# Reordering of the per-unit work on GpSimd, ScalarE and VectorE at unit boundaries: softmax normalisation, chunk turning, low-part subtractions and reloads

A Trainium2 kernel in raw Bass, reviewed for correctness before it was run.

## The reference

~~~python
import numpy as np
import jax
import jax.numpy as jnp
def _softmax(x, axis=-1):
    return jax.nn.softmax(x, axis=axis)
def _gelu(x):
    return jax.nn.gelu(x, approximate=True)
def _silu(x):
    return jax.nn.silu(x)
def _sigmoid(x):
    return jax.nn.sigmoid(x)
def _layernorm(x, axis=-1, eps=1e-05):
    m = jnp.mean(x, axis=axis, keepdims=True)
    v = jnp.var(x, axis=axis, keepdims=True)
    return (x - m) / jnp.sqrt(v + eps)
def _scatter_add(tgt, idx, src, axis=0):
    return tgt.at[idx].add(src)
def _segment_sum(src, seg, n):
    return jax.ops.segment_sum(src, seg, n)
kernel_name = 'mk_seq_preln_d1_jaxref_r8_61decb'
def setup_inputs(seed: int=0):
    np.random.seed(seed)
    _w = jnp.asarray
    def _L0_attn_setup():
        import jax, jax.numpy as jnp
        import numpy as np
        import math
        NH, NKV, D = (32, 8, 128)
        def _alibi_slopes(n):
            cp2 = 2 ** math.floor(math.log2(n))
            base = 2.0 ** (-8.0 / cp2)
            slopes = base ** np.arange(1, cp2 + 1, dtype=np.float32)
            if cp2 != n:
                extra_base = 2.0 ** (-4.0 / cp2)
                extra = extra_base ** np.arange(1, 1 + 2 * (n - cp2), 2, dtype=np.float32)
                slopes = np.concatenate([slopes, extra])
            return slopes.astype(np.float32)
        key = jax.random.key(seed)
        k1, k2, k3 = jax.random.split(key, 3)
        B, S, H = (4, 128, 512)
        qkv_out = NH * D + 2 * NKV * D
        return {'hidden_states': jax.random.normal(k1, (B, S, H), jnp.float32) * 0.02, 'w_qkv': jax.random.normal(k2, (H, qkv_out), jnp.float32) * 0.02, 'w_o': jax.random.normal(k3, (NH * D, H), jnp.float32) * 0.02}
    _L0_attn_in = _L0_attn_setup()
    def _L0_ffn_setup():
        import jax, jax.numpy as jnp
        import numpy as np
        IN_F = 512
        OUT_F = 512
        N_CLUSTERS = 64
        THRESHOLD = 0.01
        TEMPERATURE = 0.1
        BATCH, SEQ = (4, 256)
        key = jax.random.key(seed)
        k1, k2, k3, k4, k5 = jax.random.split(key, 5)
        s = 1.0 / np.sqrt(IN_F)
        return {'input': jax.random.normal(k1, (BATCH, SEQ, IN_F), dtype=jnp.float32), 'weight': jax.random.normal(k2, (OUT_F, IN_F), dtype=jnp.float32) * s, 'bias': jax.random.uniform(k3, (OUT_F,), dtype=jnp.float32, minval=-s, maxval=s), 'centroids': jax.random.normal(k4, (N_CLUSTERS, IN_F), dtype=jnp.float32) * s, 'assignments': jax.random.randint(k5, (OUT_F,), 0, N_CLUSTERS, dtype=jnp.int32)}
    _L0_ffn_in = _L0_ffn_setup()
    _d = {'L0_attn_hidden_states': _L0_attn_in['hidden_states'], 'L0_attn_w_qkv': _L0_attn_in['w_qkv'], 'L0_attn_w_o': _L0_attn_in['w_o'], 'L0_ffn_weight': _L0_ffn_in['weight'], 'L0_ffn_bias': _L0_ffn_in['bias'], 'L0_ffn_centroids': _L0_ffn_in['centroids'], 'L0_ffn_assignments': _L0_ffn_in['assignments']}
    _x0 = _d['L0_attn_hidden_states']
    _d['L0_attn_hidden_states'] = jax.random.normal(jax.random.fold_in(jax.random.key(seed), 1), (8, 256, 512), dtype=_x0.dtype)
    del _x0
    return _d
def reference(L0_attn_hidden_states, L0_attn_w_qkv, L0_attn_w_o, L0_ffn_weight, L0_ffn_bias, L0_ffn_centroids, L0_ffn_assignments):
    def _L0_attn_ref(hidden_states, w_qkv, w_o):
        import jax, jax.numpy as jnp
        import numpy as np
        import math
        NH, NKV, D = (32, 8, 128)
        def _alibi_slopes(n):
            cp2 = 2 ** math.floor(math.log2(n))
            base = 2.0 ** (-8.0 / cp2)
            slopes = base ** np.arange(1, cp2 + 1, dtype=np.float32)
            if cp2 != n:
                extra_base = 2.0 ** (-4.0 / cp2)
                extra = extra_base ** np.arange(1, 1 + 2 * (n - cp2), 2, dtype=np.float32)
                slopes = np.concatenate([slopes, extra])
            return slopes.astype(np.float32)
        B, S, H = hidden_states.shape
        G = NH // NKV
        scale = D ** (-0.5)
        qkv = hidden_states @ w_qkv
        q = qkv[..., :NH * D].reshape(B, S, NKV, G, D)
        k = qkv[..., NH * D:NH * D + NKV * D].reshape(B, S, NKV, D)
        v = qkv[..., NH * D + NKV * D:].reshape(B, S, NKV, D)
        scores = jnp.einsum('bqhgd,bkhd->bhgqk', q, k) * scale
        slopes = jnp.asarray(_alibi_slopes(NH)).reshape(NKV, G)
        pos = jnp.arange(S)
        rel = pos[:, None] - pos[None, :]
        sqrt_dist = jnp.sqrt(jnp.maximum(rel, 0).astype(jnp.float32))
        bias = -slopes[:, :, None, None] * sqrt_dist
        bias = jnp.where(rel[None, None] >= 0, bias, -jnp.inf)
        attn = jax.nn.softmax(scores + bias[None], axis=-1)
        out = jnp.einsum('bhgqk,bkhd->bqhgd', attn, v).reshape(B, S, NH * D)
        return out @ w_o
    def _L0_ffn_ref(input, weight, bias, centroids, assignments):
        import jax, jax.numpy as jnp
        import numpy as np
        IN_F = 512
        OUT_F = 512
        N_CLUSTERS = 64
        THRESHOLD = 0.01
        TEMPERATURE = 0.1
        BATCH, SEQ = (4, 256)
        shape = input.shape
        x = input.reshape(-1, shape[-1])
        dots = jax.nn.softmax(x @ centroids.T / TEMPERATURE, axis=-1)
        hits = dots > THRESHOLD
        query_sel = jnp.any(hits, axis=1)
        cluster_sel = jnp.any(hits, axis=0)
        row_sel = cluster_sel[assignments]
        dense = x @ weight.T + bias
        out = jnp.where(query_sel[:, None] & row_sel[None, :], dense, jnp.zeros((), dense.dtype))
        return out.reshape(*shape[:-1], -1)
    x = L0_attn_hidden_states
    x = x + _L0_attn_ref(_layernorm(x, axis=-1), L0_attn_w_qkv, L0_attn_w_o)
    x = x + _L0_ffn_ref(_layernorm(x, axis=-1), L0_ffn_weight, L0_ffn_bias, L0_ffn_centroids, L0_ffn_assignments)
    return x
_drawn_inputs = setup_inputs
def setup_inputs(seed=0):
    import zlib
    import numpy as np
    out = dict(_drawn_inputs(seed))
    spreads = {}
    factors = {'L0_ffn_bias': 3.354}
    for name, (base, spread) in spreads.items():
        noise = np.random.default_rng([zlib.crc32(name.encode()), seed]).standard_normal(out[name].shape)
        drawn = base * np.exp(spread * noise) if base else spread * noise
        out[name] = jnp.asarray(drawn.astype(out[name].dtype))
    for name, factor in factors.items():
        out[name] = (out[name] * factor).astype(out[name].dtype)
    return out
~~~

## The kernel before

This version passed the check below.

Parts that the change does not touch are left out, as marked.

~~~python
from contextlib import ExitStack
import concourse.bass as bass
from concourse import mybir
ALU = mybir.AluOpType
ACT = mybir.ActivationFunctionType
F32 = mybir.dt.float32
F32R = mybir.dt.float32r
BF16 = mybir.dt.bfloat16
I32 = mybir.dt.int32
AX_X = mybir.AxisListType.X
P = 128
BATCH, SEQ, HID = 8, 256, 512
NH, NKV, D = 32, 8, 128
HPG = NH // NKV
TOK = BATCH * SEQ
TILES = TOK // P
NC = HID // P
UT = 512
QUADS = TOK // UT
TPQ = UT // P
UNITS = NKV * QUADS
QKV_W = (HPG + 2) * D
SCALE = float(D) ** -0.5
LN_EPS = 1e-5
MASKED = -3.0e38
BIGGEST = 3.0e38
CLUSTERS = 64
INV_TEMP = 1.0 / 0.10000000149011612
THRESHOLD = 0.01
ALIBI_BASE = 2.0 ** (-8.0 / NH)
CHUNKS = 6
SCORE_BANKS = 8
PAIRS = SCORE_BANKS // 2
PROB_TILES = 3
RING = 5
BLK = 32
QTILES = 4
STEPS = 7
WPAIRS = 3
KV = 2
S1, S2, S3, S4 = range(4)
T1, T2, T3, T4, B12 = range(5)
X_HIS = 8
KEPT, FIRST, SECOND = range(3)
COMBINED = 14
QK_LOS = 6
X_SLOT = {T2: 2, T1: 3, T3: 4, T4: 6}
X_ORDER = (T2, T1, T3, T4)
STEP_PARTS = 2 * STEPS
W_PARTS = 2 * STEPS
def build(nc, x_in, w_qkv, w_o, w_ffn, b_ffn, cents, assign, out):
    ctx = ExitStack()
    with ctx:
        def sem(name):
            return ctx.enter_context(nc.semaphore(name))
        def sb(name, shape, dt, where=ctx):
            return where.enter_context(nc.sbuf_tensor(name, shape, dt))
# ... lines 58 to 123 left out
        turned = nc.dram_tensor("turned", [CHUNKS, P, 512], F32, kind="Internal").ap()
        turned_v = nc.dram_tensor("turned_v", [P, UT], F32, kind="Internal").ap()
        xs = nc.dram_tensor("xs", [QUADS, P, STEPS * 4 * SEQ], F32, kind="Internal").ap()
        ps = ctx.enter_context(nc.psum_tensor("ps", [P, 8, 512], F32))
        PJ = (0, 1)
        TR = (2, 3)
        PV = (4, 5)
        SC = (6, 7)
# ... lines 132 to 217 left out
        LN_STEPS = 6
        FFN_STEPS = 4
        LAST = UNITS - 1
        WT_BANKS = (PV[0], TR[0], PV[1], TR[1], PJ[1])
        LOGIT_BANK = TR[0]
        MASK_BANK = PJ[1]
        STORES = ((0, 4), (4, 4), (8, 4), (12, 2), (14, 1), (15, 1))
# ... lines 225 to 271 left out
        def raw_chunk(g, c):
            if isinstance(g, int) and g == 0:
                at = (QUADS - 1) * TPQ * HID
                return acc[:, at:at + QKV_W] if c == NC - 1 else raw[:, (0, 2, 1)[c], :]
# ... lines 276 to 278 left out
        def w_partial(g, c, s):
            return (first_sums if isinstance(g, int) and g == 0 and c == 1 else w_sums)[:, s, :, :]
        def w_source(g, c, n):
            if n == 0:
# ... lines 283 to 288 left out
        def w_count(g, c, n):
            if isinstance(g, int) and g == 0:
                return 2 * n + c + 1
            return g * W_PARTS + c * STEPS + n + 1
# ... lines 293 to 296 left out
        def out_bank(u, k):
            return PJ[1] if isinstance(u, int) and u == UNITS else (TR[0], TR[1], PJ[1], PJ[0])[k]
        FIRST_SC = (SC[0], SC[1], PJ[1], PJ[0], PJ[1], PJ[0], SC[0], SC[1])
        def is_first(u):
            return isinstance(u, int) and u == 0
        def score_bank(u, i):
            return FIRST_SC[i] if is_first(u) else SC[i % 2]
# ... lines 304 to 319 left out
        LAST_CHUNK = (0, 2, 3, 5)
# ... lines 321 to 396 left out
        def _(pool):
# ... lines 398 to 400 left out
            pool.iota(cluster_id[:], [[0, 1]], base=0, channel_multiplier=1,
                      allow_small_or_imprecise_dtypes=True).then_inc(ffn_consts, 1)
            pool.iota(dist[:], [[-1, SEQ]], base=P, channel_multiplier=1,
                      allow_small_or_imprecise_dtypes=True).then_inc(pool_step, 1)
            pool.wait_ge(pool_step, 2)
            pool.affine_select(out=ident[:], in_=ident[:], compare_op=ALU.not_equal, fill=1.0, base=0,
# ... lines 407 to 416 left out
            O_SLOT = (1, 2, 0, 1)
            def load_o(g, h):
                pool.dma_start(raw[:, O_SLOT[h], 0:HID], w_o[bass.ds(g * (HPG * D) + h * D, D), :]).then_inc(o_loaded[h], 16)
            def split_o(g, h):
                if isinstance(g, int) and g == 0:
                    pool.wait_ge(first_o_loaded, 16)
                    source = acc[:, rows(2, h, 1)]
# ... lines 424 to 447 left out
            X_PARTS = ((0, 2), (2, 4), (4, 7))
            def load_x(u, quad, part):
# ... lines 450 to 454 left out
                pool.dma_start(flat[:, at], xs[quad, :, at]).then_inc(x_back[part], 16)
            def k_lo(u, order, buffer, b):
                pool.wait_ge(qk_hi_done, u * 6 + order + 1)
                pool.tensor_tensor(k_part(1, b), tokens(kept(buffer, True)), k_part(0, b).bitcast(F32),
                                   ALU.subtract).then_inc(qk_lo_done, 1)
            def q_lo(u, order, buffer, f, b):
                pool.wait_ge(qk_hi_done, u * 6 + order + 1)
                pool.tensor_tensor(q_part(qT_lo, f, b), kept(buffer, False), q_part(qT_hi, f, b).bitcast(F32),
                                   ALU.subtract).then_inc(qk_lo_done, 1)
            def pT_lo_part(u, c):
                pool.wait_ge(pT_hi_done, u * CHUNKS + c + 1)
                pool.tensor_tensor(ring_slot(c), whole_slot(c), pT_hi[:, c % 2, :].bitcast(F32),
                                   ALU.subtract).then_inc(pT_lo_done, 1)
            def v_lo_part(u):
                pool.wait_ge(v_hi_done, u + 1)
                pool.tensor_tensor(v_lo[:].rearrange("p t (a e) -> p a t e", a=P // BLK),
                                   vT[:].rearrange("p (a t e) -> p a t e", a=P // BLK, t=TPQ),
                                   v_hi[:].rearrange("p t (a e) -> p a t e", a=P // BLK).bitcast(F32),
                                   ALU.subtract).then_inc(v_lo_done, 1)
            def scale_bias(g):
                pool.wait_ge(scores_biased, g * (SCORE_BANKS * QUADS))
                pool.sem_inc(pool_marks, 1)
                pool.tensor_scalar(bias[:], bias[:], ALIBI_BASE ** HPG, 1.0, ALU.mult, ALU.mult).then_inc(bias_ready, 1)
            def body(g, k, prepare=False):
                u = g * QUADS + k
                new_group = k == 0
                new_out = k == 1
                last = isinstance(u, int) and u == LAST
                late = not isinstance(u, int) or u >= QUADS - 1
                def back(part):
                    if late and not last:
                        load_x(u, (k + 1) % QUADS, part)
                pT_lo_part(u, 0)
                pT_lo_part(u, 1)
                if new_out and not (isinstance(g, int) and g == 0):
                    split_o(g, 0)
                    pool.wait_ge(wo_split, g * HPG + 1)
                    load_o(g, 3)
                    split_o(g, 1)
                k_lo(u, 0, FIRST, 1)
                q_lo(u, 1, FIRST, 0, 1)
                if new_group:
                    scale_bias(g)
                back(0)
                if new_out and not (isinstance(g, int) and g == 0):
                    split_o(g, 2)
                pT_lo_part(u, 2)
                if new_out and not (isinstance(g, int) and g == 0):
                    split_o(g, 3)
                    wo_done(g)
                q_lo(u, 2, FIRST, 1, 0)
                back(1)
                pT_lo_part(u, 3)
                k_lo(u, 3, SECOND, 0)
                q_lo(u, 4, SECOND, 0, 0)
                pT_lo_part(u, 4)
                q_lo(u, 5, KEPT, 1, 1)
                back(2)
                pT_lo_part(u, 5)
                if prepare:
                    for n in range(4):
                        w_lo_part(g + 1, 0, n)
                        if n == 0:
                            pool.wait_ge(w_lo_done, g * W_PARTS + W_PARTS + 1)
                            pool.wait_ge(w_sum, g * 8 + 8 + 4)
                            load_w(g + 1, 3)
                if isinstance(u, int) and u < QUADS - 1:
                    for i in range(4):
                        t_lo_part(u + 1, i)
                    save_x(u + 1)
                v_lo_part(u)
                if prepare:
                    for n in range(4, STEPS):
                        w_lo_part(g + 1, 0, n)
                    for n in range(STEPS):
                        w_lo_part(g + 1, 1, n)
                    pool.wait_ge(w_lo_done, g * W_PARTS + 2 * W_PARTS)
                    pool.wait_ge(w_sum, g * 8 + 16)
                    for h in range(3):
                        load_o(g + 1, h)
                if k == 2 and not (isinstance(g, int) and g == NKV - 1):
                    pool.wait_ge(ln_mm, TPQ * QUADS)
                    for c in range(3):
                        load_w(g + 1, c)
            for n in range(STEPS):
                for c in range(2):
                    w_lo_part(0, c, n)
            k_lo(0, 0, FIRST, 1)
            q_lo(0, 1, FIRST, 0, 1)
            pool.wait_ge(dist_ready, 1)
            pool.affine_select(out=dist[:], in_=dist[:], compare_op=ALU.not_equal, fill=0.0, base=P,
# ... lines 546 to 549 left out
            pool.wait_ge(dist_sq, 3)
            q_lo(0, 2, FIRST, 1, 0)
            for h in range(HPG):
                i = pool.tensor_scalar(bias[:, h, :], dist[:], ALIBI_BASE ** (h + 1), 1.0, ALU.mult, ALU.mult)
                i.then_inc(dist_sq, 1)
            pool.wait_ge(dist_sq, 3 + HPG)
            pool.sem_inc(bias_ready, 1)
            k_lo(0, 3, SECOND, 0)
            q_lo(0, 4, SECOND, 0, 0)
            q_lo(0, 5, KEPT, 1, 1)
            for h in range(HPG):
                split_o(0, h)
            wo_done(0)
            for i in range(4):
# ... lines 564 to 584 left out
            pool.wait_ge(bias_loaded, 16)
            pT_lo_part(u, 0)
            pT_lo_part(u, 1)
            with_bias(0, 0)
            with_bias(0, 1)
            pT_lo_part(u, 2)
            pT_lo_part(u, 3)
            with_bias(0, 2)
            with_bias(0, 3)
            pT_lo_part(u, 4)
            pT_lo_part(u, 5)
            for p in range(1, QUADS):
                for j in range(TPQ):
                    with_bias(p, j)
        @block.scalar
        def _(act):
# ... lines 601 to 628 left out
            def w_hi_part(g, c, n):
                if isinstance(g, int) and g == 0:
                    act.wait_ge(first_loaded[c if n == 0 else c + 2], 32)
                    if n > 1 and n < STEPS - 1:
# ... lines 633 to 641 left out
                act.activation(w_hi[:, n, c, :, :], w_source(g, c, n), ACT.Copy).then_inc(w_hi_done, 1)
            def keep(u, kv):
                act.wait_ge(step_mm, u * STEP_PARTS + (1 if kv else 2))
                if not is_first(u):
                    act.wait_ge(qk_lo_done, u * QK_LOS)
                    act.wait_ge(v_turned, u)
                act.activation(kept(KEPT, kv), bank_a(kv), ACT.Copy).then_inc(copied, 1)
            def k_hi(u, done, buffer, b):
                act.wait_ge(combined, u * COMBINED + done)
                act.activation(k_part(0, b), tokens(kept(buffer, True)), ACT.Copy).then_inc(qk_hi_done, 1)
            def q_hi(u, done, buffer, f, b):
                act.wait_ge(combined, u * COMBINED + done)
                act.activation(q_part(qT_hi, f, b), kept(buffer, False), ACT.Copy).then_inc(qk_hi_done, 1)
# ... lines 655 to 661 left out
            def exps(u, i):
# ... lines 663 to 667 left out
                ins.then_inc(exp_done, 1)
            def normalise(u, pair):
                act.wait_ge(rinv_done, u * PAIRS + pair + 1)
                for i in (2 * pair, 2 * pair + 1):
# ... lines 672 to 691 left out
                    act.activation(cT[:, :, 0, :], ps[:, WT_BANKS[NC], 0:NC * CLUSTERS].rearrange("p (c n) -> p c n", c=NC),
                                   ACT.Copy).then_inc(wT_hi_done, 1)
            def copy_logits(p):
                act.wait_ge(v_lo_done, UNITS)
                act.wait_ge(logitT_mm, p + 1)
                act.activation(logitT[:], ps[:, LOGIT_BANK, :], ACT.Copy).then_inc(logitT_copied, 1)
            def cluster_exps(p):
                act.wait_ge(cl_max_done, p + 1)
                for j in range(TPQ):
                    at = slice(j * CLUSTERS, (j + 1) * CLUSTERS)
                    ins = act.activation(cl_exp[:, at], ps[:, LOGIT_BANK, at], ACT.Exp,
                                         bias=cl_bias[:, j:j + 1], scale=INV_TEMP, accum_out=cl_sum[:, j:j + 1])
                ins.then_inc(cl_exp_done, 1)
            def scaled_bias(p):
                act.wait_ge(hits_done, p + 1)
                for j in range(TPQ):
                    act.activation(selected[:, rows(p, j, 1)], bias_bc[:], ACT.Copy,
                                   scale=selects(p)[:, j:j + 1]).then_inc(late_scaled, 1)
            def body(g, k, prepare=False):
                u = g * QUADS + k
                attn = not is_first(u)
                front = isinstance(u, int) and u < QUADS - 1
                last = isinstance(u, int) and u == LAST
                def prep(*steps):
                    for n in steps if prepare else ():
                        w_hi_part(g + 1, 0, n)
                if attn:
                    pT_hi_part(u, 0)
                    exps(u - 1, SCORE_BANKS - 2)
                keep(u, True)
                keep(u, False)
                if attn:
                    exps(u - 1, SCORE_BANKS - 1)
                    normalise(u - 1, 2)
                    pT_hi_part(u, 1)
                    normalise(u - 1, 3)
                k_hi(u, 1, FIRST, 1)
                q_hi(u, 2, FIRST, 0, 1)
                prep(0, 1)
                if attn:
                    oT_hi_part(u, 0)
                    pT_hi_part(u, 2)
                if front:
                    ln_root(u + 1)
                prep(2, 3)
                q_hi(u, 9, FIRST, 1, 0)
                if attn:
                    pT_hi_part(u, 3)
                if last:
                    ln_root(4)
                k_hi(u, 11, SECOND, 0)
                q_hi(u, 12, SECOND, 0, 0)
                if attn:
                    oT_hi_part(u, 1)
                    pT_hi_part(u, 4)
                q_hi(u, 14, KEPT, 1, 1)
                prep(4, 5, 6)
                if attn:
                    oT_hi_part(u, 2)
                    pT_hi_part(u, 5)
                exps(u, 0)
                if attn:
                    oT_hi_part(u, 3)
                if front:
                    x_hi_parts(u + 1)
                exps(u, 1)
                if front:
                    t_hi_parts(u + 1)
                v_hi_part(u)
                exps(u, 2)
                normalise(u, 0)
                if last:
                    for t in range(NC):
                        w_ffn_hi(t)
                exps(u, 3)
                normalise(u, 1)
                if prepare:
                    for n in range(STEPS):
                        w_hi_part(g + 1, 1, n)
                exps(u, 4)
                exps(u, 5)
                if last:
                    for j in range(TPQ):
                        ln_hi(4, j)
                    w_ffn_hi(NC)
            act.wait_ge(dist_sq, 1)
            act.activation(bias[:, 0, :], dist[:], ACT.Sqrt).then_inc(dist_sqrt, 1)
            ln_root(0)
            w_hi_part(0, 0, 0)
            w_hi_part(0, 1, 0)
            w_hi_part(0, 0, 1)
            w_hi_part(0, 1, 1)
            x_hi_parts(0)
            for n in (2, 3):
                for c in range(2):
                    w_hi_part(0, c, n)
            t_hi_parts(0, 0, 2)
            for n in (4, 5, 6):
                for c in range(2):
                    w_hi_part(0, c, n)
            t_hi_parts(0, 2, 4)
            for k in range(QUADS):
                body(0, k, k == QUADS - 1)
            with act.Fori(1, NKV - 1) as g:
                for k in range(QUADS):
                    body(g, k, k == QUADS - 1)
            for k in range(QUADS):
                body(NKV - 1, k)
            u = UNITS
            pT_hi_part(u, 0)
            exps(u - 1, 6)
            normalise(u - 1, 2)
            exps(u - 1, 7)
            normalise(u - 1, 3)
            pT_hi_part(u, 1)
            copy_logits(0)
            ln_root(5)
            cluster_exps(0)
            for j in range(TPQ):
                ln_hi(5, j)
            oT_hi_part(u, 0)
            pT_hi_part(u, 2)
            pT_hi_part(u, 3)
            oT_hi_part(u, 1)
            copy_logits(1)
            pT_hi_part(u, 4)
            oT_hi_part(u, 2)
            ln_root(6)
            cluster_exps(1)
            pT_hi_part(u, 5)
            for j in range(TPQ):
                ln_hi(6, j)
            oT_hi_part(u, 3)
            copy_logits(2)
            cluster_exps(2)
            scaled_bias(2)
            ln_root(7)
            for j in range(TPQ):
# ... lines 830 to 834 left out
        def _(dve):
# ... lines 836 to 890 left out
            def x_sums(L, t):
                first, second = x_blocks(L, False), x_blocks(L, True)
                if t == T1:
                    dve.wait_ge(x_hi_done, X_HIS * L + 4)
# ... lines 895 to 910 left out
            def w_partials(g, c):
                first = isinstance(g, int) and g == 0
                if first:
                    dve.wait_ge(first_loaded[c], 32)
# ... lines 915 to 930 left out
            def combine(u, n, kv):
# ... lines 932 to 936 left out
                if n == 1:
                    dve.wait_ge(copied, u * 2 + part)
                    if not is_first(u):
                        dve.wait_ge(qk_lo_done, u * QK_LOS - 3)
                    add(FIRST, KEPT, bank_c)
                elif n == 2:
                    add(KEPT, KEPT, bank_a)
                elif n == 3:
                    dve.wait_ge(combined, at + 2 + part)
                    if not is_first(u):
                        dve.wait_ge(qk_lo_done, u * QK_LOS - 1)
                    add(SECOND, KEPT, bank_c)
                elif n == 4:
                    dve.wait_ge(combined, at + 4 + part)
                    dve.wait_ge(qk_lo_done, u * QK_LOS + part)
                    add(FIRST, SECOND, bank_a)
                    add(KEPT, KEPT, bank_a)
                elif n == 5:
                    add(SECOND, SECOND, bank_c)
                else:
                    dve.wait_ge(combined, at + (8 if kv else 10))
                    add(KEPT, KEPT, bank_a)
            def turn_v(u, b):
                into = vT[:].rearrange("p (b t e) -> p t b e", b=P // BLK, t=TPQ)[:, 2 * b:2 * b + 2, :, :]
                if b == 0:
                    dve.wait_ge(combined, u * COMBINED + 7)
                    dve.wait_ge(v_lo_done, u)
                    dve.transpose(into, kept(FIRST, True).rearrange("p (t b c) -> p t b c", t=2, b=P // BLK))
                else:
                    dve.wait_ge(combined, u * COMBINED + 13)
                    dve.transpose(into, kept(KEPT, True).rearrange("p (t b c) -> p t b c", t=2, b=P // BLK)).then_inc(v_turned, 1)
            def turn(v, c):
                b, qt, kt, blocks = chunk_blocks(c)
                dve.wait_ge(probs_ready, v * PAIRS + 2 * b + qt + 1)
# ... lines 971 to 990 left out
            def add_bias(u, group, i):
                b, qt, heads = score_slices(i)
                if i == 0:
                    dve.wait_ge(bias_ready, group + 1)
                if not (is_first(u) and i < 4):
                    dve.wait_ge(p_turned, u * CHUNKS + {0: -2, 2: 0, 4: 1, 6: 3}[i // 2 * 2])
                dve.wait_ge(s_mm, u * SCORE_BANKS + i + 1)
# ... lines 998 to 1009 left out
                ins.then_inc(scores_biased, 1)
            def invert_sums(u, pair):
                dve.wait_ge(exp_done, u * SCORE_BANKS + 2 * pair + 2)
                at = slice(pair * HPG, (pair + 1) * HPG)
# ... lines 1014 to 1024 left out
            def cluster_bias(p):
                dve.wait_ge(logit_mm, p + 1)
                logits = ps[:, LOGIT_BANK, 0:TPQ * CLUSTERS].rearrange("p (t c) -> p t c", t=TPQ)
                dve.tensor_reduce(cl_nmax[:], logits, AX_X, ALU.max, negate=True).then_inc(ffn_step, 1)
                ffn_wait(p, 1)
                dve.tensor_scalar(cl_bias[:], cl_nmax[:], INV_TEMP, None, ALU.mult).then_inc(cl_max_done, 1)
            def cluster_hits(p):
                dve.wait_ge(cl_exp_done, p + 2)
                dve.reciprocal(cl_rinv[:], cl_sum[:]).then_inc(ffn_step, 1)
                ffn_wait(p, 2)
                for j in range(TPQ):
                    e = cl_exp[:, j * CLUSTERS:(j + 1) * CLUSTERS]
                    ins = dve.tensor_scalar(e, e, cl_rinv[:, j:j + 1], THRESHOLD, ALU.mult, ALU.is_gt)
                ins.then_inc(ffn_step, 1)
                ffn_wait(p, 3)
                dve.tensor_reduce(selects(p), cl_exp[:].rearrange("p (t c) -> p t c", t=TPQ), AX_X, ALU.max)
                dve.tensor_reduce(quad_hits[:, bass.ds(p * CLUSTERS, CLUSTERS)],
                                  cl_exp[:].rearrange("p (t c) -> p c t", c=CLUSTERS), AX_X, ALU.max).then_inc(ffn_step, 1)
                ffn_wait(p, 4)
                dve.sem_inc(hits_done, 1)
            def dense_part(p, j):
                n = p * TPQ + j
                at = rows(p, j, 1)
                dve.wait_ge(dense_mm, n + 1)
                dve.wait_ge(bias_added, n + 1)
                dve.scalar_tensor_tensor(selected[:, at], ps[:, dense_bank(n), :], selects(p)[:, j:j + 1], selected[:, at],
                                         ALU.mult, ALU.add).then_inc(dense_out, 1)
            def body(g, k, prepare=False):
                u = g * QUADS + k
                quad = (k + QUADS - 1) % QUADS
                attn = not is_first(u)
                front = isinstance(u, int) and u < QUADS - 1
                last = isinstance(u, int) and u == LAST
                if attn:
                    invert_sums(u - 1, 2)
                combine(u, 1, True)
                combine(u, 1, False)
                if attn:
                    invert_sums(u - 1, 3)
                    turn(u - 1, 3)
                combine(u, 2, True)
                combine(u, 2, False)
                if attn:
                    turn(u - 1, 4)
                    turn(u - 1, 5)
                combine(u, 3, True)
                combine(u, 3, False)
                if prepare:
                    w_partials(g + 1, 0)
                if attn:
                    oT_lo_part(u, 0)
                if front:
                    if k == 0:
                        set_up()
                    dve.wait_ge(x_loaded[u + 1], 16)
                    for j in ln_order(u + 1):
                        ln_stats_of(u + 1, u + 1, j)
                    ln_var(u + 1)
                if last:
                    for j in range(TPQ):
                        ln_stats_of(4, 0, j)
                    ln_var(4)
                combine(u, 4, True)
                combine(u, 4, False)
                turn_v(u, 0)
                if front:
                    ln_scale(u + 1)
                if last:
                    ln_scale(4)
                combine(u, 5, True)
                combine(u, 5, False)
                if attn:
                    oT_lo_part(u, 1)
                if front:
                    for j in ln_order(u + 1):
                        ln_apply(u + 1, j, u + 1)
                combine(u, 6, True)
                combine(u, 6, False)
                turn_v(u, 1)
# ... lines 1104 to 1119 left out
                    for j in range(TPQ):
                        ln_apply(4, j, 0)
                add_bias(u, g, 2)
                add_bias(u, g, 3)
                invert_sums(u, 0)
                if front:
                    x_sums(u + 1, T4)
                if last:
                    for t in range(NC):
                        w_ffn_lo(t)
                if prepare:
                    w_partials(g + 1, 1)
                if attn:
                    add_out(u, quad, 2)
                turn(u, 0)
                add_bias(u, g, 4)
                invert_sums(u, 1)
                add_bias(u, g, 5)
                if attn:
                    add_out(u, quad, 3)
                turn(u, 1)
                turn(u, 2)
                if last:
                    for j in range(TPQ):
                        ln_lo(4, j)
                    w_ffn_lo(NC)
                add_bias(u, g, 6)
                add_bias(u, g, 7)
            def set_up():
                dve.wait_ge(ffn_consts, 3)
                dve.wait_ge(assign_loaded, 16)
                assigned = acc[0:CLUSTERS, rows(QUADS - 1, TPQ - 1, 1)]
                step(dve.tensor_copy(assigned, assigned.bitcast(I32)))
                dve.tensor_scalar(onehot[:], assigned, cluster_id[:], None, ALU.is_equal).then_inc(onehot_ready, 1)
                dve.wait_ge(dist_sqrt, 1)
                step(dve.reciprocal(bias[:, 1, :], bias[:, 0, :]))
                step(dve.tensor_tensor(bias[:, 2, :], bias[:, 1, :], dist[:], ALU.mult))
                step(dve.tensor_tensor(bias[:, 3, :], bias[:, 2, :], bias[:, 0, :], ALU.add))
                dve.tensor_scalar(dist[:], bias[:, 3, :], -0.5 / SCALE, None, ALU.mult).then_inc(dist_ready, 1)
            for j in ln_order(0):
                dve.wait_ge(tile_loaded[j], 16)
                ln_stats_of(0, 0, j)
            ln_var(0)
            ln_scale(0)
            for j in ln_order(0):
                ln_apply(0, j, 0)
            w_partials(0, 0)
            w_partials(0, 1)
            for h in range(2):
                x_lo_b1(0, h)
            x_sums(0, T1)
            x_sums(0, T2)
            x_sums(0, T3)
# ... lines 1173 to 1175 left out
                t_lo(i)
            for k in range(QUADS):
                body(0, k, k == QUADS - 1)
            with dve.Fori(1, NKV - 1) as g:
                for k in range(QUADS):
                    body(g, k, k == QUADS - 1)
            for k in range(QUADS):
                body(NKV - 1, k)
            u = UNITS
            def finish(t, n):
                at = slice(t * HID, (t + n) * HID)
                mask = ps[:, MASK_BANK, :].bitcast(I32).rearrange("p (a n) -> p a n", a=1).broadcast_to([P, n, HID])
                dve.wait_ge(dense_out, t + n)
                dve.copy_predicated(acc[:, at].rearrange("p (t n) -> p t n", t=n), mask,
                                    selected[:, at].rearrange("p (t n) -> p t n", t=n)).then_inc(final, n)
            def ln_begin(L, quad):
                for j in range(TPQ):
                    ln_stats_of(L, quad, j)
                ln_var(L)
            def ln_rest(L, quad):
                ln_scale(L)
                for j in range(TPQ):
                    ln_apply(L, j, quad)
            def ln_lows(L):
                for j in range(TPQ):
                    ln_lo(L, j)
            invert_sums(u - 1, 2)
            ln_begin(5, 1)
            invert_sums(u - 1, 3)
            turn(u - 1, 3)
            turn(u - 1, 4)
            turn(u - 1, 5)
            cluster_bias(0)
            ln_rest(5, 1)
            cluster_hits(0)
            ln_lows(5)
            dense_part(0, 0)
            dense_part(0, 1)
            oT_lo_part(u, 0)
            ln_begin(6, 2)
            oT_lo_part(u, 1)
            dense_part(0, 2)
            cluster_bias(1)
            ln_rest(6, 2)
            add_out(u, 3, 0)
            dense_part(0, 3)
            oT_lo_part(u, 2)
            cluster_hits(1)
            add_out(u, 3, 1)
            ln_lows(6)
            dense_part(1, 0)
            oT_lo_part(u, 3)
            add_out(u, 3, 2)
            dense_part(1, 1)
            add_out(u, 3, 3)
            cluster_bias(2)
# ... lines 1232 to 1259 left out
        def _(pe):
# ... lines 1261 to 1281 left out
            def wait_operands(g, u, n):
                if isinstance(g, int) and g == 0:
                    pe.wait_ge(w_lo_done, 2 * n + 2)
                else:
                    pe.wait_ge(w_lo_done, g * W_PARTS + STEPS + n + 1)
                if is_first(u):
                    pe.wait_ge(x_lo_done, (2, 2, 4, 5, 6, 6, 7)[n])
                elif isinstance(u, int) and u < QUADS:
                    if n in (2, 3, 4, 6):
                        pe.wait_ge(t_lo_done, 4 * (u - 1) + {2: 1, 3: 2, 4: 3, 6: 4}[n])
# ... lines 1292 to 1296 left out
            def wait_bank(u, n, a):
                kv = a == KV
                if n == 0:
                    if not is_first(u):
                        if u is not None and isinstance(u, int) and u == 1 and not kv:
                            pe.wait_ge(scores_biased, (6, 5)[a])
                        pe.wait_ge(added, u * QTILES - QTILES + {KV: 2, 1: 3, 0: 4}[a])
                elif n == 1:
                    if is_first(u):
                        if not kv:
                            pe.wait_ge(x_lo_done, 3)
                            pe.wait_ge(t_sum, 3)
                    elif not kv:
                        pe.wait_ge(scores_biased, u * SCORE_BANKS - 1 + a)
                elif n == 2:
# ... lines 1312 to 1314 left out
            def project_step(g, u, n):
                wait_operands(g, u, n)
                for m, a in enumerate((KV, 1, 0) if n == 0 else (KV, 0, 1)):
                    wait_bank(u, n, a)
                    terms = [((w_hi[:, n, c, a, :], w_lo[:, n, c, a, :]), (xr[:, n, 0, c, :], xr[:, n, 1, c, :]))
                             for c in range(2)]
                    ins = three_pass(ps[:, pair_bank(n, a), 0:SEQ], terms, True, True)
                    if m != 1:
                        ins.then_inc(step_mm, 1)
# ... lines 1324 to 1332 left out
            def project_out(u, k):
                pe.wait_ge(oT_lo_done, u * QTILES + k + 1)
                terms = [((oT_hi[:, k % 3, h * P:(h + 1) * P], oT_lo[:, k % 3, h * P:(h + 1) * P]),
                          (wo_hi[:, h, :], wo_lo[:, h, :])) for h in range(HPG)]
                three_pass(ps[:, out_bank(u, k), :], terms, True, True).then_inc(wo_mm, 1)
            def scores(u, i):
                b, qt, heads = score_slices(i)
# ... lines 1340 to 1344 left out
                for h, col, _, _, _ in heads:
                    q0 = b * SEQ + qt * P
                    q_hi, q_lo = qT_hi[:, h, q0:q0 + P], qT_lo[:, h, q0:q0 + P]
                    dst = ps[:, score_bank(u, i), col:col + SEQ]
                    if qt == 0:
                        both = kT[:, 2 * b, :, :]
                        pe.matmul(dst, q_hi, both, start=True, stop=False)
                        ins = pe.matmul(dst[:, 0:P], q_lo, kT[:, 2 * b, 0, :], start=False, stop=True)
                    else:
                        ins = three_pass(dst, [((q_hi, q_lo), (kT[:, 2 * b:2 * b + 2, 0, :], kT[:, 2 * b:2 * b + 2, 1, :]))],
                                         True, True)
                ins.then_inc(s_mm, 1)
            def transpose_weights(t):
# ... lines 1358 to 1371 left out
            def transpose_logits(p):
                pe.wait_ge(logitT_copied, p + 1)
                for j in range(TPQ):
                    ins = pe.matmul(ps[:, LOGIT_BANK, j * CLUSTERS:(j + 1) * CLUSTERS], logitT[:, j * P:(j + 1) * P], fold[:],
                                    start=True, stop=True)
                ins.then_inc(logit_mm, 1)
            def dense(p, j):
# ... lines 1379 to 1383 left out
                terms = [((x_hi[:, c, at], x_lo[:, c, at]), (wT_hi[:, c, :], wT_lo[:, c, :])) for c in range(NC)]
                three_pass(ps[:, dense_bank(n), :], terms, True, True).then_inc(dense_mm, 1)
            def body(g, k):
                u = g * QUADS + k
                attn = not is_first(u)
                front = isinstance(u, int) and u < QUADS - 1
                last = isinstance(u, int) and u == LAST
                for n in range(STEPS):
                    project_step(g, u, n)
                    if attn and n >= 3:
                        if n == 3:
                            pe.wait_ge(v_lo_done, u)
                            if isinstance(u, int) and u < QUADS:
                                pe.wait_ge(t_sum, 4 * u + 4)
                        apply_v(u, n - 3)
# ... lines 1399 to 1407 left out
                if front:
                    if not attn:
                        pe.wait_ge(combined, 14)
                if attn:
# ... lines 1412 to 1504 left out
            pe.wait_ge(any_ready, 1)
            pe.matmul(ps[0:CLUSTERS, PV[0], 0:P], any_hit[:], ones[:], start=True, stop=True).then_inc(sel_mm, 1)
            dense(3, 1)
            pe.wait_ge(csel_ready, 1)
            pe.wait_ge(onehot_ready, 1)
            pe.wait_ge(added, u * QTILES + QTILES)
            pe.matmul(ps[:, MASK_BANK, :], cluster_sel[:], onehot[:], start=True, stop=True).then_inc(sel_mm, 1)
            dense(3, 2)
            dense(3, 3)
_INS = ['L0_attn_hidden_states', 'L0_attn_w_qkv', 'L0_attn_w_o', 'L0_ffn_weight', 'L0_ffn_bias', 'L0_ffn_centroids',
        'L0_ffn_assignments']
def kernel(**inputs):
# ... lines 1517 to 1521 left out
    for name in _INS:
# ... lines 1523 to 1526 left out
        args.append(nc.dram_tensor(f"in_{name}", a.shape, mybir.dt.from_np(a.dtype), kind="ExternalInput").ap())
    args.append(nc.dram_tensor("out", [TOK, HID], F32, kind="ExternalOutput").ap())
# ... lines 1529 to 1532 left out
~~~

## The change

The change shortens the critical path where one attention unit hands over to the next. The third pair's reciprocal and normalisation move from the start of the following unit to the end of their own, so that chunk 3 can be turned as soon as the next unit begins. ScalarE copies the first K/V projection out of PSUM ahead of the leftover exponentials. GpSimd issues the first two x reloads earlier, spreads the output-weight splits out, and subtracts the probability low parts in the order in which the matmuls need them.

~~~diff
--- before.py
+++ after.py
@@ -483,35 +483,37 @@
                 late = not isinstance(u, int) or u >= QUADS - 1
                 def back(part):
                     if late and not last:
                         load_x(u, (k + 1) % QUADS, part)
+                split_new = new_out and not (isinstance(g, int) and g == 0)
                 pT_lo_part(u, 0)
-                pT_lo_part(u, 1)
-                if new_out and not (isinstance(g, int) and g == 0):
+                back(0)
+                if split_new:
                     split_o(g, 0)
                     pool.wait_ge(wo_split, g * HPG + 1)
                     load_o(g, 3)
-                    split_o(g, 1)
+                pT_lo_part(u, 1)
+                back(1)
                 k_lo(u, 0, FIRST, 1)
                 q_lo(u, 1, FIRST, 0, 1)
                 if new_group:
                     scale_bias(g)
-                back(0)
-                if new_out and not (isinstance(g, int) and g == 0):
+                pT_lo_part(u, 2)
+                pT_lo_part(u, 3)
+                if split_new:
+                    split_o(g, 1)
+                q_lo(u, 2, FIRST, 1, 0)
+                if split_new:
                     split_o(g, 2)
-                pT_lo_part(u, 2)
-                if new_out and not (isinstance(g, int) and g == 0):
+                k_lo(u, 3, SECOND, 0)
+                q_lo(u, 4, SECOND, 0, 0)
+                if split_new:
                     split_o(g, 3)
                     wo_done(g)
-                q_lo(u, 2, FIRST, 1, 0)
-                back(1)
-                pT_lo_part(u, 3)
-                k_lo(u, 3, SECOND, 0)
-                q_lo(u, 4, SECOND, 0, 0)
                 pT_lo_part(u, 4)
+                pT_lo_part(u, 5)
                 q_lo(u, 5, KEPT, 1, 1)
                 back(2)
-                pT_lo_part(u, 5)
                 if prepare:
                     for n in range(4):
                         w_lo_part(g + 1, 0, n)
                         if n == 0:
@@ -714,16 +716,15 @@
                 last = isinstance(u, int) and u == LAST
                 def prep(*steps):
                     for n in steps if prepare else ():
                         w_hi_part(g + 1, 0, n)
+                keep(u, True)
                 if attn:
                     pT_hi_part(u, 0)
                     exps(u - 1, SCORE_BANKS - 2)
-                keep(u, True)
                 keep(u, False)
                 if attn:
                     exps(u - 1, SCORE_BANKS - 1)
-                    normalise(u - 1, 2)
                     pT_hi_part(u, 1)
                     normalise(u - 1, 3)
                 k_hi(u, 1, FIRST, 1)
                 q_hi(u, 2, FIRST, 0, 1)
@@ -733,11 +734,11 @@
                     pT_hi_part(u, 2)
                 if front:
                     ln_root(u + 1)
                 prep(2, 3)
+                if attn:
+                    pT_hi_part(u, 3)
                 q_hi(u, 9, FIRST, 1, 0)
-                if attn:
-                    pT_hi_part(u, 3)
                 if last:
                     ln_root(4)
                 k_hi(u, 11, SECOND, 0)
                 q_hi(u, 12, SECOND, 0, 0)
@@ -769,8 +770,9 @@
                     for n in range(STEPS):
                         w_hi_part(g + 1, 1, n)
                 exps(u, 4)
                 exps(u, 5)
+                normalise(u, 2)
                 if last:
                     for j in range(TPQ):
                         ln_hi(4, j)
                     w_ffn_hi(NC)
@@ -799,9 +801,8 @@
                 body(NKV - 1, k)
             u = UNITS
             pT_hi_part(u, 0)
             exps(u - 1, 6)
-            normalise(u - 1, 2)
             exps(u - 1, 7)
             normalise(u - 1, 3)
             pT_hi_part(u, 1)
             copy_logits(0)
@@ -1055,14 +1056,13 @@
                 attn = not is_first(u)
                 front = isinstance(u, int) and u < QUADS - 1
                 last = isinstance(u, int) and u == LAST
                 if attn:
-                    invert_sums(u - 1, 2)
+                    turn(u - 1, 3)
                 combine(u, 1, True)
                 combine(u, 1, False)
                 if attn:
                     invert_sums(u - 1, 3)
-                    turn(u - 1, 3)
                 combine(u, 2, True)
                 combine(u, 2, False)
                 if attn:
                     turn(u - 1, 4)
@@ -1142,8 +1142,9 @@
                 if last:
                     for j in range(TPQ):
                         ln_lo(4, j)
                     w_ffn_lo(NC)
+                invert_sums(u, 2)
                 add_bias(u, g, 6)
                 add_bias(u, g, 7)
             def set_up():
                 dve.wait_ge(ffn_consts, 3)
@@ -1198,12 +1199,11 @@
                     ln_apply(L, j, quad)
             def ln_lows(L):
                 for j in range(TPQ):
                     ln_lo(L, j)
-            invert_sums(u - 1, 2)
+            turn(u - 1, 3)
+            invert_sums(u - 1, 3)
             ln_begin(5, 1)
-            invert_sums(u - 1, 3)
-            turn(u - 1, 3)
             turn(u - 1, 4)
             turn(u - 1, 5)
             cluster_bias(0)
             ln_rest(5, 1)
~~~

## The check

The check is the build for the chip, then a run in the instruction-level simulator with its race detector on. The run must end, and the outputs must be finite and agree with the reference within bounds. The ways it can end:

A. it passes
B. a data race: two accesses to the same memory (SBUF, PSUM or DRAM) that nothing orders, a PSUM bank conflict among them
C. a semaphore race: a wait that different increments can meet, or an increment or clear that is not ordered with a wait and can change what the wait sees
D. deadlock or hang: instructions wait on each other for ever, whether the build finds the cycle, the simulator stops, or the run times out
E. NaN or inf turns up in an output or on the way
F. wrong values: finite, but they differ from the reference by more than the check allows
G. a read of memory that was never written or still holds another tile's data, or an access out of bounds
H. the build refuses the kernel: no space, an operand or instruction that the hardware rules do not allow, or a check of the builder such as low-precision accumulation
I. the chip stops the program with an error

## The review, before the run

**Order-only change.** No buffer, semaphore or count is added, so the risk is a wait that now sits ahead of the work that would satisfy it. Each moved call was traced against the other queues.

**Softmax chain, units 0 to 30.**
- `rinv_done` still rises in the order of pairs 0, 1, 2, 3, and `normalise` waits for `u * PAIRS + pair + 1`.
- `invert_sums(u, 2)` waits for `exp_done >= 8u + 6`, that is `exps(u, 5)`. That needs only `add_bias(u, g, 5)`, which VectorE has already issued.
- ScalarE's work before `exps(u, 5)`, including the `w_hi_part(g + 1, 1, n)` of a preparing unit, needs VectorE work from earlier in the same body. There is no cycle here.
- `turn(u - 1, 3)` needs `probs_ready >= 4(u-1) + 3`, which `normalise(u - 1, 2)` now gives in the previous body.
- `p_turned` keeps its order of chunks, so the thresholds in `add_bias` still hold.

**`keep(u, True)` first.** It waits for `step_mm`, `qk_lo_done >= 6u` and `v_turned >= u`. All three depend on the previous body and on step 0 of the projection. Step 0 does not need `exps(u-1, 6)`.

**GpSimd order.**
- `qk_lo_done` order 0 to 5 and `pT_lo_done` order 0 to 5 are unchanged.
- `back(1)` before `k_lo(u, 0)` needs steps 2 and 3 finished. Step 3 needs `combine(u, 1)`, and the first call to need `k_lo(u, 0)` is `combine(u, 4)`.
- `load_x` takes `u` while its address uses only `quad` and `part`, so its hidden lines presumably hold the wait on `step_mm`.
- `pT_lo_part(u, 3)` now precedes `q_lo(u, 2, ...)`, and ScalarE moved `pT_hi_part(u, 3)` ahead of `q_hi(u, 9, ...)` to match.
- `wo_done(g)` is later. However, TensorE issues `project_out` only after step 6 of the projection, and GpSimd needs only step 5 to get there.
- `load_o(g, 3)` reuses raw slot 1 only after `wo_split >= g * HPG + 1`, as before.

**The last unit, u = 31: the least trustworthy place.** Both bodies have an `if last:` block next to the moved calls, and the new calls sit on opposite sides of it.

ScalarE runs:
- `exps(u, 5)`
- `normalise(u, 2)`
- `if last:` `ln_hi(4, j)` for four j, then `w_ffn_hi(NC)`

VectorE runs:
- `turn(u, 2)`
- `if last:` `ln_lo(4, j)` for four j, then `w_ffn_lo(NC)`
- `invert_sums(u, 2)`

`normalise(31, 2)` waits for `rinv_done >= 31*4 + 3 = 127`. Only pairs 0 and 1 of unit 31 have been inverted, so the semaphore stands at 126. The 127th increment belongs to `invert_sums(31, 2)`.

VectorE reaches that call only after `ln_lo(4, 0)`. A low part is the value minus its high part, and `ln_hi(4, 0)` is issued only by ScalarE, after `normalise(31, 2)`. `w_ffn_lo(NC)` and `w_ffn_hi(NC)` form the same pair.

Both queues run in program order, so each engine waits for the other. The old code had no such edge: `normalise(u - 1, 2)` and `invert_sums(u - 1, 2)` came after both blocks, in the next body or the tail.

The body of `ln_lo` is not shown. Its use in `dense` as `x_lo` beside `x_hi`, and the visible hi/lo pattern elsewhere (`k_lo` waits for `qk_hi_done`), leave little room for it not to wait for `ln_hi`.

**Races.** For units 0 to 30 the moved accesses keep their own waits. `rinv` for pair 2 is rewritten only after `exps(u+1, 5)`, which ScalarE issues after `normalise(u, 2)`. Arithmetic, shapes, dtypes and PSUM banks are unchanged, so values and the build are not in doubt.

The stop comes near the end of the run, after 31 units have passed cleanly.

Chances: A 4%, B 3%, C 1%, D 88%, E 1%, F 1%, G 1%, H 0.5%, I 0.5%.

Forecast: D.

## The result

The version deadlocked.

~~~text
DeadlockException: Deadlock detected!
simulate(): machine quiescent with 32 timeline(s) still parked — deadlock:
  core 0 I-1053: parked on SemWait { wait: SyncWait { sync_type: semaphore, id: 160, ant_name: Some("pT_hi_done"), wait_mode: sem_ge_imm, wait_value: Some(193), wait_reg: None }, receive_overhead_ns: 35 }
  core 0 I-1055: parked on DeviceAcquire { device: Engine { engine: Pool, component: WAIT_STAGE }, role: OTHER, parts: DeviceParts { mask: 65535, mode: 0 } }
  core 0 I-1057: parked on DeviceAcquire { device: Engine { engine: Pool, component: WAIT_STAGE }, role: OTHER, parts: DeviceParts { mask: 65535, mode: 0 } }
  core 0 I-1059: parked on DeviceAcquire { device: Engine { engine: Pool, component: WAIT_STAGE }, role: OTHER, parts: DeviceParts { mask: 65535, mode: 0 } }
  core 0 I-1061: parked on DeviceAcquire { device: Engine { engine: Pool, component: WAIT_STAGE }, role: OTHER, parts: DeviceParts { mask: 65535, mode: 0 } }
  core 0 I-1063: parked on DeviceAcquire { device: Engine { engine: Pool, component: WAIT_STAGE }, role: OTHER, parts: DeviceParts { mask: 65535, mode: 0 } }
  core 0 I-1065: parked on DeviceAcquire { device: Engine { engine: Pool, component: WAIT_STAGE }, role: OTHER, parts: DeviceParts { mask: 65535, mode: 0 } }
  core 0 I-1067: parked on DeviceAcquire { device: Engine { engine: Pool, component: WAIT_STAGE }, role: OTHER, parts: DeviceParts { mask: 65535, mode: 0 } }
  core 0 I-1069: parked on DeviceAcquire { device: Engine { engine: Pool, component: WAIT_STAGE }, role: OTHER, parts: DeviceParts { mask: 65535, mode: 0 } }
  core 0 I-1077: parked on DeviceAcquire { device: Engine { engine: Pool, component: ISSUE_QUEUE }, role: OTHER, parts: DeviceParts { mask: 65535, mode: 0 } }
  core 0 I-188: parked on SemWait { wait: SyncWait { sync_type: semaphore, id: 180, ant_name: Some("p_turned"), wait_mode: sem_ge_imm, wait_value: Some(190), wait_reg: None }, receive_overhead_ns: 0 }
  core 0 I-2687: parked on SemWait { wait: SyncWait { sync_type: semaphore, id: 198, ant_name: Some("rinv_done"), wait_mode: sem_ge_imm, wait_value: Some(127), wait_reg: None }, receive_overhead_ns: 8 }
  core 0 I-2688: parked on DeviceAcquire { device: Engine { engine: Activation, component: WAIT_STAGE }, role: OTHER, parts: DeviceParts { mask: 65535, mode: 0 } }
  core 0 I-2689: parked on DeviceAcquire { device: Engine { engine: Activation, component: WAIT_STAGE }, role: OTHER, parts: DeviceParts { mask: 65535, mode: 0 } }
  core 0 I-2690: parked on DeviceAcquire { device: En
~~~

## The repair

A later version passed the same check. Against the failing version:

~~~diff
--- before.py
+++ after.py
@@ -1134,22 +1134,24 @@
                 turn(u, 0)
                 add_bias(u, g, 4)
                 invert_sums(u, 1)
                 add_bias(u, g, 5)
                 if attn:
                     add_out(u, quad, 3)
                 turn(u, 1)
                 turn(u, 2)
                 if last:
+                    invert_sums(u, 2)
                     for j in range(TPQ):
                         ln_lo(4, j)
                     w_ffn_lo(NC)
-                invert_sums(u, 2)
+                if not last:
+                    invert_sums(u, 2)
                 add_bias(u, g, 6)
                 add_bias(u, g, 7)
             def set_up():
                 dve.wait_ge(ffn_consts, 3)
                 dve.wait_ge(assign_loaded, 16)
                 assigned = acc[0:CLUSTERS, rows(QUADS - 1, TPQ - 1, 1)]
                 step(dve.tensor_copy(assigned, assigned.bitcast(I32)))
                 dve.tensor_scalar(onehot[:], assigned, cluster_id[:], None, ALU.is_equal).then_inc(onehot_ready, 1)
                 dve.wait_ge(dist_sqrt, 1)
~~~

## Which parts matter

Each of these was run through the same check:

- only the part of the repair at lines 1143 to 1143 (from `for j in range(TPQ):`) of the failing version: failed with a data race ("RaceCondition: Single-core race (core 0) / READ(prob) without proper synchronization with prior op WRITE(prob) which is Activation instruction #1775, but this READ is only synchronized with Activation instructions through #1773. / Prior Instruction I-2705 : ACT Activation wait:S[scores_biased]>=255 out=[dt.float32@prob_set+512:[[1536, 128], [1, 256]], dt.float32@rowsum_set+12:[[16, 128], [1, 1]]] in=[dt.float32@prob_set+512:[[1536, 128], [1, 256]], dt.float32@negmax_set+12:[[16, 128], [1, 1]], -1, 0] func=ActivationFunctionType.Exp ")
- only the part of the repair at lines 1146 to 1146 (from `invert_sums(u, 2)`) of the failing version: deadlocked, as before

## Why

**Where the two queues stand.** UNITS is 8 * 4 = 32, so LAST is 31, reached as body(7, 3). Only there are the `if last:` blocks taken.

ScalarE, in code order near the end of that body:
- `exps(u, 4)`, `exps(u, 5)`
- `normalise(u, 2)`, the moved call
- `if last:` `ln_hi(4, j)` four times, then `w_ffn_hi(NC)`

VectorE, in code order:
- `invert_sums(u, 1)`, `add_bias(u, g, 5)`, `add_out(u, quad, 3)`, `turn(u, 1)`, `turn(u, 2)`
- `if last:` `ln_lo(4, j)` four times, then `w_ffn_lo(NC)`
- `invert_sums(u, 2)`, the moved call

**The cycle.** `normalise(u, 2)` waits for `rinv_done` at 31 * 4 + 2 + 1 = 127. Units 0 to 30 give 124, and pairs 0 and 1 of unit 31 bring it to 126. The 127th increment is `invert_sums(31, 2)`, which VectorE holds behind the low-part block. That block needs the high parts, which ScalarE holds behind `normalise(31, 2)`. Each engine waits for something later in the other's queue.

**The message.** I-2687 is parked on `rinv_done` at 127, and further instructions queue behind it for the Activation wait stage. GpSimd's I-1053 waits for `pT_hi_done` at 193 = 32 * 6 + 1. That is `pT_lo_part(u, 0)` in the tail, fed by ScalarE's tail. The wait for `p_turned` at 190 = 31 * 6 + 4 fits `turn(31, 3)`, which stands in VectorE's tail. These two are consequences.

Before the change, both pair-2 calls for unit 31 stood in the tails, after both blocks, so no such edge existed.

**The repair.** It has two parts, and the runs of each part decide what each does.
- The added `invert_sums(u, 2)` ahead of `ln_lo` breaks the cycle. The wait printed in it is for `exp_done` at 31 * 8 + 6 = 254, which ScalarE supplies before `normalise(31, 2)`. Run alone, it took the run past the old stop, to a data race. The race report names an Exp that waits for `scores_biased` at 255 = 31 * 8 + 7, which `add_bias(31, g, 6)` supplies. That call lies beyond the old stop on VectorE.
- Alone, however, that part leaves the unconditional call in place, so unit 31 inverts pair 2 twice. `rinv_done` then reaches 128 without `invert_sums(31, 3)`, and `normalise(31, 3)`, which waits for 128, can pass early. The reported unsynchronised READ of `prob` fits this, because `invert_sums` carried the wait on the exponentials.
- `if not last:` removes the second call. Alone, it leaves no `invert_sums(31, 2)` anywhere, and the run deadlocked as before.

Both parts are needed together. They cure the fault rather than quiet the check, because the needed increment now comes first and exactly once. Units 0 to 30 run as in the failing version. The repair leaves the rest of the change as it was: GpSimd's order, the early `keep(u, True)`, `turn(u - 1, 3)`, and `pT_hi_part(u, 3)`. That version passed, so none of these brings a failure with it.

**Not settled.** The message is cut before any entry recognisable as VectorE's, and the bodies of `ln_lo`, `ln_hi` and the `w_ffn` helpers are left out. The run of the first part places the holder within the block `ln_lo(4, j)` to `w_ffn_lo(NC)`. `ln_lo(4, 0)` is the first candidate, but the exact wait is not shown. The reader in the race report is not named either.

## On a chip

A chip would be expected to hang as well (not run), since both engines take their instructions in program order and the waits form a cycle that no timing can break. This rests on the code's waits, those of the low-part block being inferred, and on the Trainium skill's page "Debugging Trainium Hangs", which lists an unsatisfiable set of semaphore waits as a cause of kernel hangs.

## The review in hindsight

The review was right in letter and cause. The deciding step was to treat the last unit separately and write out both engines' queues around the two `if last:` blocks. That showed the moved calls "sit on opposite sides of it".

The count then closed the case: a wait for 127 against 126 increments given. The tool reported the same value on `rinv_done`.

It rested on one inference, that `ln_lo` waits for `ln_hi`, and said so: "The body of `ln_lo` is not shown." The run of the repair's first part bears this out at the level of the block, since a call of `invert_sums(31, 2)` added ahead of it took the run past the old stop.

The review's finding that units 0 to 30 have no cycle also held. The repaired version keeps their order and passed. Some of its GpSimd remarks leaned on hidden lines, such as "presumably hold the wait on `step_mm`", but the outcome did not depend on them.

## What to carry to other kernels

When a producer call and its consumer call are moved on two in-order engines, write out both queues for every special trip (first, last, preparing) and check that the consumer does not stand ahead of work that the other engine needs before it reaches the producer. Here the general trips were sound and only the `if last:` blocks closed the cycle. When such a call is moved for one trip only, remove the old call for that trip as well: the run with both calls in place gave the semaphore an extra increment and ended in a data race.
